# A change to a kernel

A Trainium2 kernel in Tile. Each change is traced through the code before it is run; then its result is given, and at the end why.

## The inputs

From the reference program:

~~~python
kernel_name = 'mk_seq_postln_d4_jaxref_r8_31d799'
~~~

The reference program's inputs, by name, type and shape:

~~~text
L0_attn_x: float32 [8, 256, 256]
L0_attn_wq: float32 [256, 256]
L0_attn_wk: float32 [256, 64]
L0_attn_wv: float32 [256, 64]
L0_attn_wo: float32 [256, 256]
L0_ffn_gate_w: float32 [32, 256]
L0_ffn_gate_bias: float32 [32]
L0_ffn_fc1_w: float32 [128, 256]
L0_ffn_fc2_w: float32 [256, 128]
L0_ffn_w1: float32 [32, 128, 128]
L0_ffn_w2: float32 [32, 128, 128]
L0_ffn_shared_up_w: float32 [512, 256]
L0_ffn_shared_down_w: float32 [256, 512]
L1_attn_Wq: float32 [2048, 256]
L1_attn_Wk: float32 [2048, 256]
L1_attn_Wv: float32 [2048, 256]
L1_attn_Wo: float32 [256, 2048]
L1_attn_gq: float32 [128]
L1_attn_gk: float32 [128]
L1_ffn_w_router: float32 [256, 128]
L1_ffn_w_gate: float32 [256, 1024]
L1_ffn_w_up: float32 [256, 1024]
L1_ffn_w_down: float32 [128, 256]
L1_ffn_amplitudes: float32 [128, 8, 2]
L1_ffn_expert_scale: float32 [128]
L1_ffn_shared_w_gate: float32 [256, 256]
L1_ffn_shared_w_up: float32 [256, 256]
L1_ffn_shared_w_down: float32 [256, 256]
L2_attn_Wu: float32 [256, 256]
L2_attn_bu: float32 [256]
L2_attn_Wv: float32 [256, 256]
L2_attn_bv: float32 [256]
L2_attn_Wg1: float32 [64, 256]
L2_attn_bg1: float32 [64]
L2_attn_Wg2: float32 [256, 64]
L2_attn_bg2: float32 [256]
L2_attn_conv_w: float32 [256, 1, 3]
L2_attn_conv_b: float32 [256]
L2_ffn_w_gate: float32 [256, 1024]
L2_ffn_w_up: float32 [256, 1024]
L2_ffn_w_down: float32 [1024, 256]
L3_attn_Wq: float32 [256, 512]
L3_attn_Wk: float32 [256, 128]
L3_attn_Wv: float32 [256, 64]
L3_attn_Wo: float32 [256, 256]
L3_attn_lq1: float32 [16, 16]
L3_attn_lq2: float32 [16, 16]
L3_attn_lk1: float32 [16, 16]
L3_attn_lk2: float32 [16, 16]
L3_attn_rms_w: float32 [16]
L3_ffn_gate: float32 [256, 32]
L3_ffn_gate_up_proj: float32 [32, 256, 192]
L3_ffn_down_proj: float32 [32, 96, 256]
~~~

## The kernel

This version passes the check below. Parts that the changes do not touch are left out, as marked.

~~~python
import math
from contextlib import ExitStack
from functools import partial
import concourse.bass as bass
import concourse.bass_types as bass_types
import concourse.tile as tile
from concourse import mybir
from concourse._compat import with_exitstack
F32 = mybir.dt.float32
BF16 = mybir.dt.bfloat16
I32 = mybir.dt.int32
U32 = mybir.dt.uint32
AF = mybir.ActivationFunctionType
ALU = mybir.AluOpType
AX = mybir.AxisListType
P = 128
NB = 8
T = 256
D = 256
BLK = 512
NBLK = NB * T // BLK
LN_EPS = 1e-5
NEG = -1e30
# ... lines 24 to 30 stand in the diff
PHASES = ("attn0", "ffn0", "attn1", "ffn1", "attn2", "ffn2", "attn3", "ffn3")
class Model:
    def __init__(self, ctx, tc, ins, out):
        self.tc, self.nc, self.ins, self.out = tc, tc.nc, ins, out
        nc = self.nc
        self.const = ctx.enter_context(tc.tile_pool(name="const", bufs=1, side="left"))
        self.small = ctx.enter_context(tc.tile_pool(name="small", bufs=4, side="left"))
        self.psum = ctx.enter_context(
            tc.tile_pool(name="psum", bufs=2, space=bass.MemoryType.PSUM)
        )
        self.n_ev = 0
        self.rows, self.outs = (
            [
                nc.dram_tensor(f"{x}{g}", (n * P, D), F32, kind="Internal").ap()
                for g, n in enumerate(TILES)
            ]
            for x in ("rows", "outs")
# ... lines 48 to 57 stand in the diff
        c = self.const
        self.X = [c.tile([P, 2, D], F32, name=f"X{b}", tag=f"X{b}") for b in range(NB)]
        self.xT = [c.tile([P, 2, BLK], F32, name=f"xT{k}", tag=f"xT{k}") for k in range(NBLK)]
        self.ident = c.tile([P, P], F32, name="ident")
        nc.sync.dma_start(out=self.ident, in_=ins["c_ident"])
        for b in range(NB):
            (nc.sync if b % 2 == 0 else nc.scalar).dma_start(
                out=self.X[b], in_=ins["x"][b].rearrange("(t p) d -> p t d", p=P)
# ... lines 66 to 69 left out
        nc.vector.tensor_copy(self.identb, self.ident)
# ... lines 71 to 73 left out
        self.one32 = c.tile([P, 32], F32, name="one32")
        nc.vector.memset(self.one32, 1.0)
        self.nhalf = c.tile([P, 16], F32, name="nhalf")
        nc.gpsimd.memset(self.nhalf, -0.5)
    def ps(self, tag):
        return self.psum.tile([P, 512], F32, tag=tag, name=f"ps_{tag}")
# ... lines 80 to 83 left out
    def after(self, *call):
        self.left.append(call)
    def copy(self, out, in_):
        self.n_ev += 1
        if self.n_ev % 2:
            self.nc.vector.tensor_copy(out, in_)
        else:
            self.nc.scalar.copy(out, in_)
    def load(self, pool, name, shape, split=1):
        t = pool.tile(list(shape), F32, name=f"w_{name}", tag=f"w_{name}", bufs=1)
        src = self.ins[name]
        if split == 1:
            self.nc.sync.dma_start(out=t, in_=src)
        else:
            step = shape[1] // split
            for i in range(split):
                s = slice(i * step, (i + 1) * step)
                self.nc.sync.dma_start(out=t[:, s], in_=src[:, s])
        return t
# ... lines 103 to 114 left out
        pt = self.ps("t").rearrange("p (c t) -> p c t", c=2)
# ... lines 116 to 123 left out
    def residual(self, b, y):
        r = self.small.tile([P, 2, D], F32, tag="res", name="res", bufs=2)
        self.nc.vector.tensor_tensor(r, y, self.X[b], ALU.add)
        return r
# ... lines 128 to 132 left out
    def moments(self, r):
        nc = self.nc
        st = self.small.tile([P, 2, 6], F32, tag="bnst", name="bnst")
        mv = self.small.tile([P, 2, 2], F32, tag="bnmv", name="bnmv")
        rstd = self.small.tile([P, 2], F32, tag="rstd", name="rstd")
        for t in range(2):
            nc.vector.bn_stats(st[:, t, :], r[:, t, :])
            nc.vector.bn_aggr(mv[:, t, :], st[:, t, :])
        self.rsqrt(rstd, mv[:, :, 1], 1.0, LN_EPS)
        return mv, rstd
    def normed(self, b, r, mv, rstd):
        for t in range(2):
            self.nc.vector.tensor_scalar(
                self.X[b][:, t, :], r[:, t, :], mv[:, t, 0:1], rstd[:, t : t + 1],
                ALU.subtract, ALU.mult,
            )
    def norm_done(self, b, last=None):
        if self.last if last is None else last:
            self.nc.sync.dma_start(
                out=self.out[b].rearrange("(t p) d -> p t d", p=P), in_=self.X[b]
            )
        else:
            self.transpose_x(b)
# ... lines 156 to 161 left out
        sm = self.small.tile([P, 4], F32, tag="sm", name="sm")
# ... lines 163 to 174 left out
    def top_mask(self, mask, vals, pad, k, n, fill):
        nc = self.nc
        m8 = self.small.tile([P, 8], F32, tag="m8", name="m8")
        nc.vector.max(m8, vals)
        if k < 8:
            nc.vector.memset(m8[:, k:], pad)
        rep = self.small.tile([P, n + 8 - k], F32, tag=f"rep{n}", name="rep")
        nc.vector.match_replace(rep, m8, vals, fill)
        nc.vector.tensor_tensor(mask, rep[:, :n], vals[:, :n], ALU.not_equal)
# ... lines 184 to 194 left out
    def attn0(self, w, act, start=False, beside_then=None):
# ... lines 196 to 206 left out
        qTs, kTs, E, pT = {}, {}, {}, {}
# ... lines 208 to 286 left out
            e = act.tile([P, 2, 4, P], BF16, tag="E", name="E")
# ... lines 288 to 294 left out
        def weights(b):
            qT, kT, o = qTs[b // 2], kTs[b // 2], (b % 2) * T
            for i, (kc, qc) in enumerate(((0, 0), (0, 1), (1, 1))):
# ... lines 298 to 312 left out
                for s in range(4):
                    p = act.tile([P, 4, P], F32, tag=f"pT{i}{s}", name="pT")
                    nc.scalar.activation(p.rearrange("p h q -> p (h q)"), ps[s], AF.Exp)
                    if kc == qc:
                        nc.gpsimd.affine_select(
                            p, p, pattern=[[0, 4], [1, P]], compare_op=ALU.is_ge, fill=0.0,
                            base=0, channel_multiplier=-1,
# ... lines 320 to 322 left out
        def finish(b):
            V, t0 = Vs[(b // 2) % 2], 2 * (b % 2)
            oS = act.tile([P, 2, 4, P], F32, tag="oS", name="oS")
            for qc in range(2):
# ... lines 327 to 334 left out
                self.copy(oS[:, qc].rearrange("p h q -> p (h q)"), o)
                yield 0.9 * (qc + 1)
            att = act.tile([P, 2, D], F32, tag="att", name="att")
            for qc in range(2):
                pt = self.ps("t").rearrange("p (h s d) -> p h s d", h=4, s=4)
                for h in range(4):
                    nc.tensor.transpose(
                        pt[:, h].rearrange("p s d -> p (s d)"), oS[:, qc, h, :], self.ident
# ... lines 343 to 345 left out
                nc.vector.tensor_tensor(
                    att[:, qc, :].rearrange("p (s h d) -> p h s d", s=4, h=4),
                    pt[:, :, :, 0:16],
                    ri.unsqueeze(3).to_broadcast([P, 4, 4, 16]),
# ... lines 350 to 353 left out
            for t in range(2):
                for c in range(2):
                    nc.tensor.transpose(
                        pt[:, c, t * P : (t + 1) * P], att[:, t, c * P : (c + 1) * P], self.ident
                    )
            aT = act.tile([P, 2, T], F32, tag="aT", name="aT")
            self.copy(aT, pt)
# ... lines 361 to 365 left out
                        y[:, t, :], aT[:, c, t * P : (t + 1) * P], w["wo"][:, c, :],
                        start=(c == 0), stop=(c == 1),
                    )
            r = self.residual(b, y)
# ... lines 370 to 384 stand in the diff
                try:
# ... lines 386 to 391 stand in the diff
        first = project(0)
        for _ in first:
            pass
        ahead = None
        prev = maxima(0)
        for _ in range(3):
            next(prev)
        for b in range(NB):
            nxt = None
            if b + 1 < NB:
                if (b + 1) % 2 == 0 and ahead is not None:
                    drain(ahead)
                nxt = maxima(b + 1)
            if b % 2 == 0 and b // 2 + 1 < NBLK:
                ahead = project(b // 2 + 1)
                beside.append(ahead)
            next(prev, None)
            mine = weights(b)
            for i in range(3):
                if nxt is not None:
                    next(nxt)
                    fill(2.2)
                if i == 0:
                    spread(b)
                next(mine)
# ... lines 417 to 423 stand in the diff
        rms = self.load(keep, "a3_rms_w", [P, 1])
        l = pool.tile([P, 4, 256], F32, name="w_l", tag="w_l")
        for i, x in enumerate(("lq1", "lk1", "lq2", "lk2")):
            self.nc.sync.dma_start(out=l[:, i, :], in_=self.ins[f"a3_{x}"].to_broadcast([P, 256]))
        return dict(
            l=l,
            wq=self.load(pool, "a3_wq", [P, 2, 1024], split=2),
            wk=self.load(pool, "a3_wk", [P, 2, 512]),
# ... lines 432 to 438 left out
    def attn3(self, w, act, keep, start=False, beside=None):
# ... lines 440 to 443 left out
        for i in range(2):
            pr = l[:, 2 * i, :]
            nc.vector.tensor_tensor(pr, pr, l[:, 2 * i + 1, :], ALU.mult)
            sm = act.tile([P, 16], F32, tag=f"lsm{i}", name="lsm", bufs=1)
            nc.vector.tensor_reduce(sm, pr.rearrange("p (h d) -> p h d", d=16), AX.X, ALU.add)
            nc.scalar.activation(sm, sm, AF.Exp)
            e.append(sm)
# ... lines 451 to 462 left out
        def project(b):
            if start:
                self.transpose_x(b)
            xT = self.xT[b // 2][:, :, (b % 2) * T : (b % 2 + 1) * T]
            qT = act.tile([P, 8, T], F32, tag="qT", name="qT")
            kT = act.tile([P, 2, T], F32, tag="kT", name="kT")
            def turn(out, wt, i, tab):
                ps = self.ps("t")[:, :T]
                for c in range(2):
                    nc.tensor.matmul(
                        ps, wt[:, c, i * P : (i + 1) * P], xT[:, c, :],
                        start=(c == 0), stop=(c == 1),
                    )
                nc.vector.tensor_tensor(out, ps, tab, ALU.mult)
# ... lines 477 to 675 left out
        projections, ends, done = [], [], []
        def step(queue, n=1):
            while n and queue:
                if next(queue[0], StopIteration) is StopIteration:
                    queue.pop(0)
                else:
                    n -= 1
        for _ in project(0):
# ... lines 684 to 687 left out
        for n in range(len(units) + 3):
# ... lines 689 to 691 left out
            if u and u.qc == 0 and u.h0 == 0:
                step(projections, 100)
                if u.b + 1 < NB:
                    projections.append(project(u.b + 1))
# ... lines 696 to 704 left out
            next(halves, None)
            step(projections, 2 if u and u.qc == 0 else 1)
            step(ends)
            next(halves, None)
            next(halves, None)
            step(others)
            if at(2):
                at(2).turned()
# ... lines 713 to 719 stand in the diff
        ones = act.tile([P, P], BF16, tag="r_ones", name="r_ones", bufs=1)
# ... lines 721 to 783 stand in the diff
        return expert
    def scatter(self, rows, slots, source):
        n, K = slots.shape[1:]
        views = bass_types.dram_disjoint_views(rows, n * K)
        for t in range(n):
            for k in range(K):
# ... lines 790 to 796 stand in the diff
    def ffn0_load(self, pool, keep):
        return dict(
            gate=self.load(pool, "f0_gate", [P, 2, 32]),
            bias=self.load_row(pool, "f0_bias", 32),
            fc1=self.load(pool, "f0_fc1", [P, 2, P]),
            behind=self.load(pool, "c_behind", [P, P]),
            iota=self.load(pool, "c_iota", [P, 33]),
            up=self.load(pool, "f0_up", [P, 2, 512]),
# ... lines 805 to 817 stand in the diff
                    lg[:, t, :], x(t, c), w["gate"][:, c, :], start=(c == 0), stop=(c == 1)
                )
        sc = act.tile([P, n, 32], F32, tag="r_sc", name="r_sc", bufs=1)
        nc.scalar.activation(sc, lg, AF.Sigmoid)
        sb = act.tile([P, n, 32], F32, tag="r_sb", name="r_sb", bufs=1)
        nc.vector.tensor_tensor(
# ... lines 824 to 842 stand in the diff
                nc.vector.max(top[:, t, e, :], sb[:, t, 8 * e : 8 * e + 8])
            if t % 4 == 3:
# ... lines 845 to 853 stand in the diff
            sb.rearrange("p t (g e) -> p (t g) e", e=8),
# ... lines 855 to 888 stand in the diff
        hs = act.tile([P, 4, BLK], F32, tag="hs", name="hs", bufs=1)
        for m in range(4):
            pu = self.ps("a" if m % 2 else "s")
            for c in range(2):
                nc.tensor.matmul(
# ... lines 894 to 900 stand in the diff
        for i in range(2):
            y = self.ps("o").rearrange("p (t d) -> p t d", t=2)
            for t in range(2):
                cols = slice((2 * i + t) * P, (2 * i + t + 1) * P)
                for m in range(4):
                    nc.tensor.matmul(
                        y[:, t, :], hs[:, m, cols], w["down"][:, m, :],
                        start=(m == 0), stop=(m == 3),
                    )
            X = self.X[2 * blk + i]
            nc.vector.tensor_tensor(X, y, X, ALU.add)
# ... lines 912 to 1031 stand in the diff
                    self.transpose_x(b)
            for _ in self.ffn0_sort(w, 0, act, keep):
                pass
        sort = self.ffn0_sort(w, 1, act, keep)
# ... lines 1036 to 1044 stand in the diff
        put = self.ffn0_combine(w, 0, keep)
# ... lines 1046 to 1054 stand in the diff
        return self.ffn0_combine(w, 1, keep)
    def attn1_load(self, pool):
        w = {x: self.load(pool, f"a1_{x}", [P, 2, 2048], split=2) for x in ("wq", "wk", "wv")}
        w["gq"] = self.load(pool, "a1_gq", [P, 1])
        w["gk"] = self.load(pool, "a1_gk", [P, 1])
        return w
    def attn1(self, w, act, beside, then, start=False):
        nc = self.nc
        eps = 1e-5
        w["wo"] = self.load(act, "a1_wo", [P, 16, D], split=2)
        gqk = act.tile([P, 1], F32, tag="gqk", name="gqk", bufs=1)
        nc.vector.tensor_tensor(gqk, w["gq"], w["gk"], ALU.mult)
        attTs, ends = {}, []
        class Unit:
            def __init__(u, b, g):
                u.b, u.g = b, g
                u.cols = slice(512 * g, 512 * g + 512)
# ... lines 1072 to 1077 left out
            def project(u, which, t):
                ps = self.ps("a")
                for c in range(2):
                    nc.tensor.matmul(
                        ps, self.xt(u.b, t, c), w[which][:, c, u.cols],
# ... lines 1083 to 1085 left out
            def squares(u, ps, out):
                sq = act.tile([P, 4, P], F32, tag="sq", name="sq")
                nc.scalar.activation(sq.rearrange("p h d -> p (h d)"), ps, AF.Square)
# ... lines 1089 to 1123 left out
            def scores(u, qc, h0):
# ... lines 1125 to 1132 left out
                sc = self.ps("s").rearrange("p (j k) -> p j k", k=nk)
# ... lines 1134 to 1160 left out
            def turn_weights(u, h0):
                u.pT = []
                for h in (h0, h0 + 1):
                    pt = self.ps("t")
                    nc.tensor.transpose(pt[:, 0:P], u.p[0][:, h, :], self.ident)
                    for i in range(2):
                        nc.tensor.transpose(
                            pt[:, (i + 1) * P : (i + 2) * P],
                            u.p[1][:, h, i * P : (i + 1) * P], self.ident,
                        )
                    pT = act.tile([P, 3 * P], F32, tag="pT", name="pT", bufs=4)
                    self.copy(pT, pt[:, : 3 * P])
                    u.pT.append(pT)
            def weigh(u, h0):
                o = self.ps("o").rearrange("p (h t) -> p h t", h=2)
                for j, pT in enumerate(u.pT):
                    hd = slice((h0 + j) * P, (h0 + j + 1) * P)
# ... lines 1178 to 1185 left out
                self.copy(attTs[u.b][:, 4 * u.g + h0 : 4 * u.g + h0 + 2, :], o)
        def finish(b):
# ... lines 1188 to 1195 left out
            r = self.residual(b, y)
            m = self.moments(r)
            yield
            self.normed(b, r, *m)
            yield
            self.norm_done(b)
            yield
# ... lines 1203 to 1209 stand in the diff
        others = [beside]
        if start:
            for b in range(NB):
                self.transpose_x(b)
# ... lines 1214 to 1249 left out
    def ffn1_load(self, pool):
        return dict(
# ... lines 1252 to 1255 left out
            up=self.load(pool, "f1_up", [P, 2, 1024], split=2),
            down=self.load(pool, "f1_down", [P, D]),
# ... lines 1258 to 1261 left out
    def ffn1_router(self, w, blk, act):
        nc = self.nc
        lg = self.ps("o").rearrange("p (t e) -> p t e", t=4)
# ... lines 1265 to 1270 left out
        pr = act.tile([P, 4, P + 4], F32, tag="r_pr", name="r_pr")
# ... lines 1272 to 1277 left out
        sm = self.small.tile([P, 4], F32, tag="sm", name="sm")
# ... lines 1279 to 1288 left out
        pt = self.ps("t")
# ... lines 1290 to 1307 left out
        sm = act.tile([P, 1], F32, tag="m_sm", name="m_sm", bufs=1)
# ... lines 1309 to 1362 left out
        def turn():
            blk, t, pm, m = ms.pop(0)
            nc.tensor.transpose(pm[:, t * P : (t + 1) * P], m, self.ident)
            if t < 3:
                return
            mT = act.tile([P, 4, P], F32, tag="mT", name="mT")
            self.copy(mT.rearrange("p t q -> p (t q)"), pm)
            for i in range(2):
                y = self.ps("o").rearrange("p (t d) -> p t d", t=2)
                for t in range(2):
                    tt = 2 * i + t
                    nc.tensor.matmul(y[:, t, :], mT[:, tt, :], w["down"], start=True, stop=False)
                    for m in range(2):
                        nc.tensor.matmul(
                            y[:, t, :], hs[blk][:, m, tt * P : (tt + 1) * P],
                            w["sdown"][:, m, :], start=False, stop=(m == 1),
                        )
                self.add_norm(2 * blk + i, y)
# ... lines 1381 to 1408 left out
        zero = act.tile([P, 3, D], F32, tag="zero", name="zero", bufs=1)
        nc.gpsimd.memset(zero, 0.0)
        for rows, tiles in zip(self.rows, TILES):
# ... lines 1412 to 1419 left out
            hT = act.tile([65, BLK], F32, tag=f"hT{i}", name="hT", bufs=1)
# ... lines 1421 to 1512 left out
    def ffn2(self, w, act, start=False):
        nc = self.nc
        H, A, ys = {}, {}, {}
# ... lines 1516 to 1560 left out
        def outputs(n, i):
            blk, half = divmod(n, 2)
# ... lines 1563 to 1586 left out
        ends, n_all = [], 2 * NBLK
        for n in range(n_all + 1):
            chosen = choose(n - 1) if n else iter(())
# ... lines 1590 to 1600 left out
        for x in ends:
            for _ in x:
                pass
    def ffn3_load(self, pool):
        return dict(
            gate=self.load(pool, "f3_gate", [P, 2, 32]),
            behind=self.load(pool, "c_behind", [P, P]),
            iota=self.load(pool, "c_iota", [P, 33]),
            gup=self.load(pool, "f3_gup", [P, 32, 2, 192], split=8),
        )
    def ffn3_sort(self, w, g, act):
        nc = self.nc
        first, n = GROUPS[g]
        n *= 2
        lg = self.ps("t")[:, : n * 32].rearrange("p (t e) -> p t e", e=32)
        for t in range(n):
            for c in range(2):
                nc.tensor.matmul(
                    lg[:, t, :], self.xt(first + t // 2, t % 2, c), w["gate"][:, c, :],
# ... lines 1620 to 1622 left out
        nc.vector.tensor_reduce(nm, lg, AX.X, ALU.max)
        pr = act.tile([P, n, 32], F32, tag="r_pr", name="r_pr", bufs=1)
        nc.vector.tensor_tensor(
            pr, lg, nm.unsqueeze(2).to_broadcast([P, n, 32]), ALU.subtract
# ... lines 1627 to 1630 left out
        idx = act.tile([P, n, 8], U32, tag="r_idx", name="r_idx", bufs=1)
        for t in range(n):
            nc.vector.max(top[:, t, :], pr[:, t, :])
            nc.vector.max_index(idx[:, t, :], top[:, t, :], pr[:, t, :])
            if t % 4 == 3 or t == n - 1:
# ... lines 1636 to 1642 stand in the diff
        wt = self.const.tile([P, n, 4], F32, tag=f"r_w{g}", name="r_w", bufs=1)
        sm = act.tile([P, n], F32, tag="r_sm", name="r_sm", bufs=1)
        nc.vector.tensor_reduce(sm, top[:, :, 0:4], AX.X, ALU.add)
        nc.vector.reciprocal(sm, sm)
        nc.vector.tensor_tensor(
            wt, top[:, :, 0:4], sm.unsqueeze(2).to_broadcast([P, n, 4]), ALU.mult
        )
        self.sorted[g] = wt, slots, expert
        yield
        for i, _ in enumerate(rows):
            if i % 3 != 0:
                yield
    def ffn3_experts(self, w, g, act):
        nc = self.nc
        rows, outs, expert, tiles = self.rows[g], self.outs[g], self.sorted[g][2], TILES[g]
        xg, xT, h, hT, er = {}, {}, {}, {}, {}
        def fetch(j):
            if j >= tiles:
                return
            n = min(3, tiles - j)
            x = act.tile([P, 3, D], F32, tag="xg", name="xg", bufs=4)
            nc.sync.dma_start(
                out=x[:, :n], in_=rows[j * P : (j + n) * P].rearrange("(n p) d -> p n d", p=P)
            )
            for i in range(n):
                xg[j + i] = x[:, i, :]
        def turn(j):
            if j % 3 == 0:
                fetch(j + 6)
            pt = self.ps("t")[:, : 2 * P].rearrange("p (c q) -> p c q", c=2)
            for c in range(2):
                nc.tensor.transpose(pt[:, c, :], xg[j][:, c * P : (c + 1) * P], self.ident)
            xT[j] = act.tile([P, 2, P], F32, tag="xTg", name="xTg", bufs=3)
            nc.vector.tensor_copy(xT[j], pt)
        def up(j):
            er[j] = nc.tensor.value_load(expert[0:1, j : j + 1], min_val=0, max_val=31)
            ps = self.ps("a")[:, :192]
            for c in range(2):
                nc.tensor.matmul(
                    ps, xT[j][:, c, :], w["gup"][:, bass.ds(er[j], 1), c, :].rearrange(
                        "p o f -> p (o f)"
                    ),
                    start=(c == 0), stop=(c == 1),
                )
            sg = act.tile([P, 96], F32, tag="sg", name="sg", bufs=3)
            nc.scalar.activation(sg, ps[:, 0:96], AF.Silu)
            h[j] = act.tile([P, 96], F32, tag="h", name="h", bufs=3)
            nc.vector.tensor_tensor(h[j], sg, ps[:, 96:192], ALU.mult)
        def turn_back(j):
            pt = self.ps("s")[:96, :P]
            nc.tensor.transpose(pt, h[j], self.ident)
            hT[j] = act.tile([96, P], F32, tag="hT", name="hT", bufs=LAG)
            nc.scalar.copy(hT[j], pt)
        def down(j):
            ps = self.ps("o")[:, :D]
            nc.tensor.matmul(
                ps, hT[j], self.down[:, bass.ds(er[j], 1), :].rearrange("p o d -> p (o d)"),
                start=True, stop=True,
            )
            i = j % 3
            if i == 0:
                er["y"] = act.tile([P, 3, D], F32, tag="yg", name="yg", bufs=2)
            y = er["y"]
            nc.scalar.copy(y[:, i, :], ps)
            if i == 2 or j == tiles - 1:
                nc.sync.dma_start(
                    out=outs[(j - i) * P : (j + 1) * P].rearrange("(n p) d -> p n d", p=P),
                    in_=y[:, : i + 1],
                )
# ... lines 1712 to 1723 left out
        first, n = GROUPS[g]
        wt, slots, _ = self.sorted[g]
        ys, rs = {}, {}
# ... lines 1727 to 1730 left out
                ys[t] = act.tile([P, 4, D], F32, tag="yk", name="yk", bufs=4)
# ... lines 1732 to 1753 left out
        self.down = None
# ... lines 1755 to 1764 left out
        for j, _ in enumerate(self.ffn3_experts(w, 0, act)):
# ... lines 1766 to 1772 left out
        put = self.ffn3_combine(0, act)
        for _ in self.ffn3_experts(w, 1, act):
            next(put, None)
        for _ in put:
            pass
        for _ in self.ffn3_combine(1, act):
# ... lines 1779 to 1787 left out
        load = getattr(m, phases[i] + "_load")
# ... lines 1789 to 1839 left out
    turn = (np.arange(16) + 8) % 16
# ... lines 1841 to 1938 left out
~~~

## The check

Each version is built for the chip and then run in the instruction-level simulator with its race detector on. The run must end, and the outputs must be finite and agree with the reference within bounds. A version can fail by a data race, a semaphore race, a deadlock, NaN or inf, wrong values, a read of memory that it has not written, or a refusal by the build. The simulator fills memory that was never written with NaN and refuses most reads of bytes that still belong to an earlier tile. Tile gives a tile its slot at its first write; tiles of one tag take their slots in the order in which the code first writes them, while other ready work may be reordered; a deadlock over slots is found when the kernel is built. The race detector takes semaphore waits and drains, with what follows from them, as order. Queue order serves between TensorE's matmuls and transposes, except in the row-tile case below; on another engine it does not order a compute instruction's write after an earlier compute instruction's read, whatever the distance. It also counts as data races, when nothing orders them, two engines on one PSUM bank and 32-partition quadrant, reads included; two matmuls from different row tiles of one tiling mode into one bank and quadrant; and two Pool instructions in which different Q7 cores both read or both write the same 16 partitions, the cores being counted from each operand's start partition. A wait on an engine's compute instruction covers its earlier compute instructions. Most reads of SBUF or PSUM bytes last written under another tensor's name are refused, padding included.

## Change 1, to the kernel above

~~~diff
--- before.py
+++ after.py
@@ -24,7 +24,8 @@
 GROUPS = ((0, 4), (4, 4))
 GROUPS0 = ((0, 4), (4, 4))
 TILES = [(n * T * 4 + 32 * (P - 1)) // P for _, n in GROUPS]
-TILES0 = [-(-(n * T * 8 + 32 * (P - 1)) // P // 4) * 4 for _, n in GROUPS0]
+TILES0 = [(n * T * 2 + 4 * (P - 1)) // P for _, n in GROUPS0]
+ROW0 = P + 8
 LAG = 8
 COMPUTE = {getattr(mybir.EngineType, x) for x in ("PE", "DVE", "Activation", "Pool")}
 MANUAL = ("ffn0", "attn1", "ffn2", "attn3", "ffn3")
@@ -48,10 +49,10 @@
         )
         self.lrows, self.louts = (
             [
-                nc.dram_tensor(f"{x}{g}", (n * P, P), F32, kind="Internal").ap()
+                nc.dram_tensor(f"{x}{g}", (n * P, d), F32, kind="Internal").ap()
                 for g, n in enumerate(TILES0)
             ]
-            for x in ("lrows", "louts")
+            for x, d in (("lrows", ROW0), ("louts", P))
         )
         self.left = []
         self.sorted, self.sorted0 = {}, {}
@@ -370,15 +371,18 @@
             yield 1.7
             self.norm(b, r)
             if beside_then and b == GROUPS0[0][1] - 1:
-                beside.append(0.3 for _ in beside_then(act))
+                sorting.append(beside_then(act))
             yield 0.5
-        zero = act.tile([P, 4, P], F32, tag="zero", name="zero", bufs=1)
+        zero = act.tile([P, 4, ROW0], F32, tag="zero", name="zero", bufs=1)
         nc.gpsimd.memset(zero, 0.0)
         for rows, tiles in zip(self.lrows, TILES0):
             for i in range(0, tiles, 4):
+                n = min(4, tiles - i)
                 nc.sync.dma_start(
-                    out=rows[i * P : (i + 4) * P].rearrange("(n p) d -> p n d", p=P), in_=zero
-                )
+                    out=rows[i * P : (i + n) * P].rearrange("(n p) d -> p n d", p=P),
+                    in_=zero[:, :n],
+                )
+        sorting = []
         beside = []
         def fill(us):
             while us > 0 and beside:
@@ -386,6 +390,9 @@
                     us -= next(beside[0])
                 except StopIteration:
                     beside.pop(0)
+            for _ in range(2):
+                if sorting and next(sorting[0], sorting) is sorting:
+                    sorting.pop()
         def drain(until):
             while until in beside:
                 fill(0.1)
@@ -417,7 +424,7 @@
                 fill(2.2)
             beside.append(finish(b))
             prev = nxt
-        while beside:
+        while beside or sorting:
             fill(1.0)
     def attn3_load(self, pool, keep):
         wo = self.load(keep, "a3_wo", [P, 2, D])
@@ -713,7 +720,7 @@
             ends += done
             done.clear()
         return ends + others
-    def place(self, w, act, keep, name, idx, n):
+    def place(self, w, act, keep, name, idx, n, E=32, tag="t"):
         nc, K = self.nc, idx.shape[2]
         behind = act.tile([P, P], BF16, tag="r_behind", name="r_behind", bufs=1)
         nc.gpsimd.tensor_copy(behind, w["behind"])
@@ -721,63 +728,60 @@
         nc.gpsimd.memset(ones, 1.0)
         fi = act.tile([P, n, K], F32, tag="r_fi", name="r_fi", bufs=1)
         nc.vector.tensor_copy(fi, idx)
-        one = act.tile([P, n, K, 32], BF16, tag="r_one", name="r_one", bufs=1)
+        one = act.tile([P, n, K, E], BF16, tag="r_one", name="r_one", bufs=1)
         nc.vector.tensor_tensor(
             one.rearrange("p t k e -> p (t k) e"),
-            w["iota"][:, 0:32].unsqueeze(1).to_broadcast([P, K * n, 32]),
-            fi.rearrange("p t k -> p (t k)").unsqueeze(2).to_broadcast([P, K * n, 32]),
+            w["iota"][:, 0:E].unsqueeze(1).to_broadcast([P, K * n, E]),
+            fi.rearrange("p t k -> p (t k)").unsqueeze(2).to_broadcast([P, K * n, E]),
             ALU.is_equal,
         )
         yield
         count, rank = (
-            self.ps("t")[:, : n * 32].rearrange("p (t e) -> p t e", e=32) for _ in range(2)
+            self.ps(tag)[:, : n * E].rearrange("p (t e) -> p t e", e=E) for _ in range(2)
         )
         for x, m in ((count, ones), (rank, behind)):
             for k in range(K):
                 nc.tensor.matmul(x, m, one[:, :, k, :], start=(k == 0), stop=(k == K - 1))
-        upto = act.tile([P, n, 32], F32, tag="r_upto", name="r_upto", bufs=1)
+        upto = act.tile([P, n, E], F32, tag="r_upto", name="r_upto", bufs=1)
         nc.vector.tensor_copy(upto[:, 0, :], count[:, 0, :])
         for t in range(1, n):
             nc.vector.tensor_tensor(upto[:, t, :], count[:, t, :], upto[:, t - 1, :], ALU.add)
-        ti = act.tile([P, 32], I32, tag="r_ti", name="r_ti", bufs=1)
+        ti = act.tile([P, E], I32, tag="r_ti", name="r_ti", bufs=1)
         nc.vector.tensor_scalar(ti, upto[:, n - 1, :], float(P - 1), None, ALU.add)
         slot = upto
         nc.vector.tensor_tensor(slot, rank, upto, ALU.add)
         yield
-        tiles = act.tile([P, 32], F32, tag="r_tiles", name="r_tiles", bufs=1)
-        ends = act.tile([P, 32], F32, tag="r_ends", name="r_ends", bufs=1)
+        tiles = act.tile([P, E], F32, tag="r_tiles", name="r_tiles", bufs=1)
+        ends = act.tile([P, E], F32, tag="r_ends", name="r_ends", bufs=1)
         nc.vector.tensor_scalar(ti, ti, 7, None, ALU.arith_shift_right)
         nc.vector.tensor_copy(tiles, ti)
-        nc.vector.tensor_tensor_scan(ends, self.one32, tiles, 0.0, ALU.mult, ALU.add)
-        base = act.tile([P, 32], F32, tag="r_base", name="r_base", bufs=1)
+        nc.vector.tensor_tensor_scan(ends, self.one32[:, :E], tiles, 0.0, ALU.mult, ALU.add)
+        base = act.tile([P, E], F32, tag="r_base", name="r_base", bufs=1)
         nc.vector.tensor_tensor(base, ends, tiles, ALU.subtract)
         nc.vector.tensor_scalar(base, base, float(P), None, ALU.mult)
         nc.vector.tensor_tensor(
-            slot, slot, base.unsqueeze(1).to_broadcast([P, n, 32]), ALU.add
+            slot, slot, base.unsqueeze(1).to_broadcast([P, n, E]), ALU.add
         )
         yield
         fs = act.tile([P, K, n], F32, tag="r_fs", name="r_fs", bufs=1)
-        yield from self.chosen(act, one, slot, fs)
+        for k in range(K):
+            mine = act.tile([P, n, E], F32, tag="r_pr", name="r_mine", bufs=1)
+            nc.vector.tensor_tensor(mine, one[:, :, k, :], slot, ALU.mult)
+            nc.vector.tensor_reduce(fs[:, k, :], mine, AX.X, ALU.add)
+            if k % 2 == 1 and k < K - 1:
+                yield
         slots = keep.tile([P, n, K], U32, tag=f"{name}_slots", name="r_slots", bufs=1)
         nc.vector.tensor_copy(slots, fs.rearrange("p k t -> p t k"))
         yield
         return one, slots, ends
-    def chosen(self, act, one, x, out):
-        K, n = out.shape[1:]
-        for k in range(K):
-            mine = act.tile([P, n, 32], F32, tag="r_pr", name="r_mine", bufs=1)
-            self.nc.vector.tensor_tensor(mine, one[:, :, k, :], x, ALU.mult)
-            self.nc.vector.tensor_reduce(out[:, k, :], mine, AX.X, ALU.add)
-            if k % 2 == 1 and k < K - 1:
-                yield
-    def tile_experts(self, w, act, keep, name, ends):
-        nc = self.nc
-        past = act.tile([P, 32], F32, tag="r_past", name="r_past", bufs=1)
+    def tile_experts(self, w, act, keep, name, ends, tag="t"):
+        nc, E = self.nc, ends.shape[1]
+        past = act.tile([P, E], F32, tag="r_past", name="r_past", bufs=1)
         nc.vector.tensor_scalar(past, ends, w["iota"][:, 32:33], None, ALU.is_le)
         te = act.tile([P, 1], F32, tag="r_te", name="r_te", bufs=1)
         nc.vector.tensor_reduce(te, past, AX.X, ALU.add)
-        nc.vector.tensor_scalar(te, te, 31.0, None, ALU.min)
-        pt = self.ps("t")[0:1, :P]
+        nc.vector.tensor_scalar(te, te, float(E - 1), None, ALU.min)
+        pt = self.ps(tag)[0:1, :P]
         nc.tensor.transpose(pt, te, self.ident)
         expert = keep.tile([1, P], I32, tag=f"{name}_te", name="r_te", bufs=1)
         nc.vector.tensor_copy(expert, pt)
@@ -790,7 +794,7 @@
                 self.nc.gpsimd.indirect_dma_start(
                     out=views[K * t + k],
                     out_offset=bass.IndirectOffsetOnAxis(ap=slots[:, t, k : k + 1], axis=0),
-                    in_=source(t),
+                    in_=source(t, k),
                     in_offset=None,
                 )
                 yield
@@ -805,13 +809,13 @@
             down=self.load(pool, "f0_down", [P, 4, D]),
             fc2=self.load(keep, "f0_fc2", [P, D]),
         )
-    def ffn0_sort(self, w, g, act, keep):
+    def ffn0_sort(self, w, g, act, keep, tag="a"):
         nc = self.nc
         first, n = GROUPS0[g]
         n *= 2
         def x(t, c):
             return self.xt(first + t // 2, t % 2, c)
-        lg = self.ps("t")[:, : n * 32].rearrange("p (t e) -> p t e", e=32)
+        lg = self.ps(tag)[:, : n * 32].rearrange("p (t e) -> p t e", e=32)
         for t in range(n):
             for c in range(2):
                 nc.tensor.matmul(
@@ -824,19 +828,21 @@
             sb, sc, w["bias"].unsqueeze(1).to_broadcast([P, n, 32]), ALU.add
         )
         yield
-        lat = keep.tile([P, n, P], F32, tag="lat", name="lat", bufs=1)
+        lat = keep.tile([P, n, 2, ROW0], F32, tag="lat", name="lat", bufs=1)
         for i in range(0, n, 4):
-            pl = self.ps("t").rearrange("p (t l) -> p t l", t=4)
+            pl = self.ps(tag).rearrange("p (t l) -> p t l", t=4)
             for t in range(4):
                 for c in range(2):
                     nc.tensor.matmul(
                         pl[:, t, :], x(i + t, c), w["fc1"][:, c, :], start=(c == 0), stop=(c == 1)
                     )
-            nc.scalar.copy(lat[:, i : i + 4, :], pl)
+            for k in range(2):
+                nc.scalar.copy(lat[:, i : i + 4, k, 0:P], pl)
             yield
         top = act.tile([P, n, 4, 8], F32, tag="r_top", name="r_top", bufs=1)
-        gs = act.tile([P, n, 10], F32, tag="r_gs", name="r_gs", bufs=1)
-        pen = act.tile([P, n, 4], F32, tag="r_pen", name="r_pen", bufs=1)
+        gs = act.tile([P, n, 8], F32, tag="r_gs", name="r_gs", bufs=1)
+        best = act.tile([P, n, 8], F32, tag="r_best", name="r_best", bufs=1)
+        idx = act.tile([P, n, 8], U32, tag="r_idx", name="r_idx", bufs=1)
         nc.vector.memset(gs, NEG)
         for t in range(n):
             for e in range(4):
@@ -845,9 +851,14 @@
                 yield
         nc.vector.tensor_tensor(gs[:, :, 0:4], top[:, :, :, 0], top[:, :, :, 1], ALU.add)
         for t in range(n):
-            self.top_mask(pen[:, t, :], gs[:, t, :], NEG, 2, 4, -3e30)
-            if t % 4 == 3:
-                yield
+            nc.vector.max(best[:, t, :], gs[:, t, :])
+            nc.vector.max_index(idx[:, t, :], best[:, t, :], gs[:, t, :])
+        yield
+        one, slots, ends = yield from self.place(
+            w, act, keep, f"f0{g}", idx[:, :, 0:2], n, E=4, tag=tag
+        )
+        pen = act.tile([P, n, 4], F32, tag="r_pen", name="r_pen", bufs=1)
+        nc.vector.tensor_tensor(pen, one[:, :, 0, :], one[:, :, 1, :], ALU.add)
         nc.vector.tensor_scalar(pen, pen, -NEG, NEG, ALU.mult, ALU.add)
         nc.vector.tensor_tensor(
             sb.rearrange("p t (g e) -> p (t g) e", e=8),
@@ -855,34 +866,34 @@
             pen.rearrange("p t g -> p (t g)").unsqueeze(2).to_broadcast([P, 4 * n, 8]),
             ALU.add,
         )
-        best = act.tile([P, n, 8], F32, tag="r_best", name="r_best", bufs=1)
-        idx = act.tile([P, n, 8], U32, tag="r_idx", name="r_idx", bufs=1)
+        expert = self.tile_experts(w, act, keep, f"f0{g}", ends, tag=tag)
+        yield
+        cw = act.tile([P, n, 32], F32, tag="cw", name="cw", bufs=1)
         for t in range(n):
-            nc.vector.max(best[:, t, :], sb[:, t, :])
-            nc.vector.max_index(idx[:, t, :], best[:, t, :], sb[:, t, :])
+            self.top_mask(cw[:, t, :], sb[:, t, :], NEG, 8, 32, -3e30)
             if t % 4 == 3:
                 yield
-        one, slots, ends = yield from self.place(w, act, keep, f"f0{g}", idx, n)
-        rows = self.scatter(self.lrows[g], slots, lambda t: lat[:, t, :])
-        next(rows)
-        expert = self.tile_experts(w, act, keep, f"f0{g}", ends)
-        next(rows)
-        yield
-        wk = act.tile([P, 8, n], F32, tag="r_wk", name="r_wk", bufs=1)
-        for _ in self.chosen(act, one, sc, wk):
-            next(rows)
-            yield
+        nc.vector.tensor_tensor(cw, cw, sc, ALU.mult)
         sm = act.tile([P, n], F32, tag="r_sm", name="r_sm", bufs=1)
-        wt = keep.tile([P, n, 8], F32, tag=f"f0{g}_w", name="r_w", bufs=1)
-        nc.vector.tensor_reduce(sm, wk.rearrange("p k t -> p t k"), AX.X, ALU.add)
+        nc.vector.tensor_reduce(sm, cw, AX.X, ALU.add)
         nc.vector.reciprocal(sm, sm)
         nc.vector.tensor_scalar(sm, sm, 2.5, None, ALU.mult)
-        nc.vector.tensor_tensor(
-            wt, wk.rearrange("p k t -> p t k"), sm.unsqueeze(2).to_broadcast([P, n, 8]), ALU.mult
-        )
-        self.sorted0[g] = wt, slots, expert
-        for _ in rows:
-            yield
+        nc.vector.tensor_tensor(cw, cw, sm.unsqueeze(2).to_broadcast([P, n, 32]), ALU.mult)
+        yield
+        for k in range(2):
+            mine = act.tile([P, n, 32], F32, tag="r_cm", name="r_cm", bufs=1)
+            nc.vector.tensor_tensor(
+                mine.rearrange("p t (g e) -> p t g e", e=8),
+                cw.rearrange("p t (g e) -> p t g e", e=8),
+                one[:, :, k, :].unsqueeze(3).to_broadcast([P, n, 4, 8]),
+                ALU.mult,
+            )
+            nc.vector.tensor_reduce(
+                lat[:, :, k, P:], mine.rearrange("p t (g e) -> p t e g", e=8), AX.X, ALU.add
+            )
+        yield
+        self.sorted0[g] = slots, expert
+        yield from self.scatter(self.lrows[g], slots, lambda t, k: lat[:, t, k, :])
     def ffn0_shared(self, w, blk, act):
         nc = self.nc
         xT = self.xT[blk]
@@ -894,7 +905,7 @@
                     pu, w["up"][:, c, m * P : (m + 1) * P], xT[:, c, :],
                     start=(c == 0), stop=(c == 1),
                 )
-            relu = act.tile([P, BLK], F32, tag="relu", name="relu")
+            relu = act.tile([P, BLK], F32, tag="relu", name="relu", bufs=3)
             nc.scalar.activation(relu, pu, AF.Relu)
             nc.vector.tensor_tensor(hs[:, m, :], relu, relu, ALU.mult)
             yield
@@ -912,120 +923,119 @@
             yield
     def ffn0_experts(self, w1, w2, g, act):
         nc = self.nc
-        rows, outs, expert = self.lrows[g], self.louts[g], self.sorted0[g][2]
+        rows, outs, expert = self.lrows[g], self.louts[g], self.sorted0[g][1]
         tiles = TILES0[g]
-        xg, xT, h, hT, er, ys = {}, {}, {}, {}, {}, {}
-        def tiles_of(dram, j):
-            return dram[j * P : (j + 4) * P].rearrange("(n p) d -> p n d", p=P)
+        xg, xT, h, er, wc, acc = {}, {}, {}, {}, {}, {}
         def fetch(j):
             if j < tiles:
-                xg[j] = act.tile([P, 4, P], F32, tag="xg", name="xg", bufs=4)
-                nc.sync.dma_start(out=xg[j], in_=tiles_of(rows, j))
+                n = min(2, tiles - j)
+                x = act.tile([P, 2, ROW0], F32, tag="xg", name="xg", bufs=4)
+                nc.sync.dma_start(
+                    out=x[:, :n], in_=rows[j * P : (j + n) * P].rearrange("(n p) d -> p n d", p=P)
+                )
+                for i in range(n):
+                    xg[j + i] = x[:, i, :]
         def turn(j):
-            if j % 4 == 0:
-                fetch(j + 8)
-            pt = self.ps("t")[:, : 2 * P]
-            for i in range(2):
-                nc.tensor.transpose(
-                    pt[:, i * P : (i + 1) * P], xg[j - j % 4][:, j % 4 + i, :], self.ident
-                )
-            xT[j] = act.tile([P, 2 * P], F32, tag="xTg", name="xTg", bufs=3)
+            if j % 2 == 0:
+                fetch(j + 4)
+            e = nc.scalar.value_load(expert[0:1, j : j + 1], min_val=0, max_val=3)
+            wc[j] = act.tile([P, 8, P], F32, tag="wc", name="wc", bufs=2)
+            nc.scalar.copy(
+                wc[j].rearrange("p e f -> p (e f)"),
+                w1[:, bass.ds(e, 1), :].rearrange("p o f -> p (o f)"),
+            )
+            pt = self.ps("a")[:, :P]
+            nc.tensor.transpose(pt, xg[j][:, :P], self.ident)
+            xT[j] = act.tile([P, P], F32, tag="xTg", name="xTg", bufs=3)
             nc.vector.tensor_copy(xT[j], pt)
-        def up(j):
-            ps = self.ps("a")[:, : 2 * P]
-            for i in range(2):
-                er[j + i] = nc.tensor.value_load(
-                    expert[0:1, j + i : j + i + 1], min_val=0, max_val=31
-                )
-                cols = slice(i * P, (i + 1) * P)
+        def up(s):
+            j, half = divmod(s, 2)
+            ps = self.ps("s")
+            for i in range(4):
                 nc.tensor.matmul(
-                    ps[:, cols], xT[j][:, cols],
-                    w1[:, bass.ds(er[j + i], 1), :].rearrange("p o f -> p (o f)"),
+                    ps[:, i * P : (i + 1) * P], wc[j][:, 4 * half + i, :], xT[j],
                     start=True, stop=True,
                 )
-            h[j] = act.tile([P, 2 * P], F32, tag="hg", name="hg", bufs=3)
-            nc.scalar.activation(h[j], ps, AF.Relu)
-        def turn_back(j):
-            pt = self.ps("s")[:, : 2 * P]
-            for i in range(2):
-                cols = slice(i * P, (i + 1) * P)
-                nc.tensor.transpose(pt[:, cols], h[j][:, cols], self.ident)
-            hT[j] = act.tile([P, 2 * P], F32, tag="hT", name="hT", bufs=3)
-            nc.scalar.activation(hT[j], pt, AF.Square)
-        def down(j):
-            ps = self.ps("o")[:, : 2 * P]
-            for i in range(2):
-                cols = slice(i * P, (i + 1) * P)
+            relu = act.tile([P, BLK], F32, tag="relu", name="relu", bufs=3)
+            nc.scalar.activation(relu, ps, AF.Relu)
+            h[s] = act.tile([P, BLK], F32, tag="hg", name="hg", bufs=3)
+            nc.gpsimd.tensor_tensor(h[s], relu, relu, ALU.mult)
+        def down(s):
+            j, half = divmod(s, 2)
+            if half == 0:
+                er[j] = nc.tensor.value_load(expert[0:1, j : j + 1], min_val=0, max_val=3)
+                acc[j] = act.tile([P, P], F32, tag="yg", name="yg", bufs=3)
+            ps = self.ps("t")
+            for i in range(4):
+                k = (4 * half + i) * P
                 nc.tensor.matmul(
-                    ps[:, cols], hT[j][:, cols],
-                    w2[:, bass.ds(er[j + i], 1), :].rearrange("p o f -> p (o f)"),
+                    ps[:, i * P : (i + 1) * P], h[s][:, i * P : (i + 1) * P],
+                    w2[:, bass.ds(er[j], 1), k : k + P].rearrange("p o f -> p (o f)"),
                     start=True, stop=True,
                 )
-            i = j % 4
-            if i == 0:
-                ys[0] = act.tile([P, 4, P], F32, tag="yg", name="yg", bufs=2)
-            y = ys[0]
-            nc.vector.tensor_copy(y[:, i : i + 2, :].rearrange("p n d -> p (n d)"), ps)
-            if i == 2:
-                nc.sync.dma_start(out=tiles_of(outs, j - 2), in_=y)
+            for i in range(4):
+                c = xg[j][:, P + 4 * half + i : P + 4 * half + i + 1]
+                y = ps[:, i * P : (i + 1) * P]
+                if half == 0 and i == 0:
+                    nc.vector.tensor_scalar(acc[j], y, c, None, ALU.mult)
+                else:
+                    nc.vector.scalar_tensor_tensor(acc[j], y, c, acc[j], ALU.mult, ALU.add)
+            if half == 1:
+                nc.sync.dma_start(out=outs[j * P : (j + 1) * P], in_=acc[j])
         fetch(0)
-        fetch(4)
-        for j in range(0, tiles + 6, 2):
-            for i, f in ((0, turn), (2, up), (4, turn_back), (6, down)):
-                if 0 <= j - i < tiles:
-                    f(j - i)
+        fetch(2)
+        turn(0)
+        for s in range(2 * tiles + 2):
+            if s < 2 * tiles:
+                up(s)
+            if s % 2 == 0 and s // 2 + 1 < tiles:
+                turn(s // 2 + 1)
+            if s >= 2:
+                down(s - 2)
             yield
     def ffn0_combine(self, w, g, keep):
         nc = self.nc
         first, n = GROUPS0[g]
-        wt, slots, _ = self.sorted0[g]
+        slots, _ = self.sorted0[g]
         ys = {}
-        def rest(b, y):
-            r = self.residual(b, y)
-            m = self.moments(r)
-            yield
-            self.normed(b, r, *m)
-            yield
-            self.norm_done(b)
-            yield
         for t in range(2 * n + 1):
-            i = t - 1
             if t < 2 * n:
-                ys[t] = keep.tile([P, 8, P], F32, tag="yk", name="yk", bufs=3)
-            if i >= 0:
-                acc = keep.tile([P, P], F32, tag="acc", name="acc", bufs=2)
-            for k in range(8):
-                if t < 2 * n:
+                ys[t] = keep.tile([P, 2, P], F32, tag="yk", name="yk", bufs=3)
+                for k in range(2):
                     nc.gpsimd.indirect_dma_start(
                         out=ys[t][:, k, :], out_offset=None, in_=self.louts[g],
                         in_offset=bass.IndirectOffsetOnAxis(ap=slots[:, t, k : k + 1], axis=0),
                     )
-                if i >= 0:
-                    s = wt[:, i, k : k + 1]
-                    if k == 0:
-                        nc.vector.tensor_scalar(acc, ys[i][:, k, :], s, None, ALU.mult)
-                    else:
-                        nc.vector.scalar_tensor_tensor(
-                            acc, ys[i][:, k, :], s, acc, ALU.mult, ALU.add
-                        )
+                    yield
+            i = t - 1
+            if i < 0:
+                continue
+            acc = keep.tile([P, P], F32, tag="acc", name="acc", bufs=2)
+            nc.vector.tensor_tensor(acc, ys[i][:, 0, :], ys[i][:, 1, :], ALU.add)
+            yield
+            pt = self.ps("t")[:, :P]
+            nc.tensor.transpose(pt, acc, self.ident)
+            yT = keep.tile([P, P], F32, tag=f"yT{i % 2}", name="yT", bufs=1)
+            nc.vector.tensor_copy(yT, pt)
+            ys["T", i % 2] = yT
+            yield
+            if i % 2 == 1:
+                b = first + i // 2
+                y = self.ps("o").rearrange("p (t d) -> p t d", t=2)
+                for j in range(2):
+                    nc.tensor.matmul(y[:, j, :], ys["T", j], w["fc2"], start=True, stop=True)
+                r = self.residual(b, y)
+                m = self.moments(r)
                 yield
-            if i >= 0:
-                pt = self.ps("t")[:, :P]
-                nc.tensor.transpose(pt, acc, self.ident)
-                yT = keep.tile([P, P], F32, tag=f"yT{i % 2}", name="yT", bufs=1)
-                nc.vector.tensor_copy(yT, pt)
-                ys["T", i % 2] = yT
+                self.normed(b, r, *m)
                 yield
-                if i % 2 == 1:
-                    y = self.ps("o").rearrange("p (t d) -> p t d", t=2)
-                    for j in range(2):
-                        nc.tensor.matmul(
-                            y[:, j, :], ys["T", j], w["fc2"], start=True, stop=True
-                        )
-                    yield from rest(first + i // 2, y)
+                self.norm_done(b)
+                yield
     def ffn0(self, w, act, keep, start=False):
-        w1 = self.load(act, "f0_w1", [P, 32, P], split=4)
-        w2 = self.load(act, "f0_w2", [P, 32, P], split=4)
+        w1, w2 = (
+            self.load(act, x, [P, 32, P], split=4).rearrange("p (g e) f -> p g (e f)", g=4)
+            for x in ("f0_w1", "f0_w2")
+        )
         if 0 not in self.sorted0:
             if start:
                 for b in range(NB):
@@ -1036,9 +1046,7 @@
         for blk in range(2):
             for _ in self.ffn0_shared(w, blk, act):
                 next(sort, None)
-                next(sort, None)
         for _ in self.ffn0_experts(w1, w2, 0, act):
-            next(sort, None)
             next(sort, None)
         for _ in sort:
             pass
@@ -1046,9 +1054,7 @@
         for blk in range(2, 4):
             for _ in self.ffn0_shared(w, blk, act):
                 next(put, None)
-                next(put, None)
         for _ in self.ffn0_experts(w1, w2, 1, act):
-            next(put, None)
             next(put, None)
         for _ in put:
             pass
@@ -1203,7 +1209,7 @@
         def step():
             while ends and next(ends[0], StopIteration) is StopIteration:
                 ends.pop(0)
-            for _ in range(3):
+            for _ in range(1):
                 if others and next(others[0], StopIteration) is StopIteration:
                     others.pop(0)
                     then()
@@ -1636,7 +1642,7 @@
                 yield
         one, slots, ends = yield from self.place(w, act, self.const, f"f3{g}", idx[:, :, 0:4], n)
         rows = self.scatter(
-            self.rows[g], slots, lambda t: self.X[first + t // 2][:, t % 2, :]
+            self.rows[g], slots, lambda t, k: self.X[first + t // 2][:, t % 2, :]
         )
         next(rows)
         expert = self.tile_experts(w, act, self.const, f"f3{g}", ends)
~~~

### Trace

1. The hunks in order.
 - `TILES0` becomes `(n*T*2 + 4*(P-1))//P`, and `ROW0 = 136`. `lrows` rows are 136 wide; `louts` rows stay 128.
 - attn0: `zero` is [P,4,136] with a partial last store. The sort moves from `beside` to a new list `sorting`, stepped twice per `fill`.
 - `place` and `tile_experts` take `E` and `tag`; `chosen` is inlined; `source(t, k)`.
 - `ffn0_sort`: PSUM tag "a", `lat` [P,8,2,136], places by group (K=2, E=4), then `cw`, `r_cm` and the coefficient columns.
 - `ffn0_shared`: `relu` has bufs=3.
 - `ffn0_experts`: `wc` copied through a ScalarE register; tags a, s, t; `h` squared on Pool; `acc` on VectorE.
 - `ffn0_combine`: two gathers per token tile. `ffn0`: regrouped weights, one `next` per step. attn1 `step`: `range(1)`. ffn3: lambda takes `k`.

2. Tile count. (4·256·2 + 508)//128 = 2556//128 = 19. Four groups share 2048 entries, so the sum of ceilings is at most floor(2556/128) = 19, and no slot reaches row 2432. Zeroing runs i = 0, 4, 8, 12, 16 with n = 4, 4, 4, 4, 3, so all 19 tiles are filled. The fetches read them as 0..1, ..., 18 (n=1). The count fits exactly.

3. Names and closures in attn0. `sorting = []` stands after `finish` is defined, but `finish` runs only in the loop below it. The append happens at b == 3, after `self.norm(b, r)`, so the sort reads xT after it is issued. `while beside or sorting: fill(1.0)` steps `sorting` even when `beside` is empty, so the scatter is fully issued before attn0 ends.

4. Group choice. `gs` is [P,8,8], memset to NEG, and columns 0:4 are written. `max` and `max_index` over 8 values give the two groups in `idx[:, :, 0:2]`. In `place`, `one` is [P,8,2,4]; count and rank are [P,32] views of two banks of tag "a". Each is a two-matmul group, start at k=0 and stop at k=1, and both are read by `upto` and `slot` before the next yield. Does `one` with a stride through k stay legal as the moving operand? It is [P,8,4], dim 0 partitions, then two element steps. `self.one32[:, :E]` matches `tiles` [P,4]. The `fs` loop with K=2 makes no yield; with K=4 it yields once, as the removed `chosen` did.

5. Expert mask. `pen` = 1 or 0 becomes 0 or -1e30 and is added to `sb`. Two groups leave 16 live experts. `top_mask(cw, sb, NEG, 8, 32, ...)` has k=8, so no padding memset and `rep` is [P,32], fully written by `match_replace`. `cw` is mask times `sc`, normalised and scaled by 2.5, the weights of the old `wt`.

6. Coefficient columns. Is a tensor with three free dims accepted? `mine`, `cw` and the broadcast `one` are [P,8,4,8]; attn0 already runs a VectorE op with [P,4,4,16] operands including a broadcast of the same rank. The reduce views `mine` as p t e g and sums g into `lat[:, :, k, P:]`, [P,8,8]. Column P+e of copy k holds the weight of expert e in group k. `lat` columns 0:128 come from two `scalar.copy` per k over i = 0 and 4, so all 136 columns exist before `scatter` reads `lat[:, t, k, :]`. `lat` has bufs=1 and the second sort's first write waits for group 0's scatters, which are already issued.

7. Weight orientation. `w1` as [P,4,1024] and `bass.ds(e, 1)` give group e's eight [l, f] blocks, copied by ScalarE into `wc`. `matmul(ps, wc[..], xT)` computes wc.T @ xT = [f, token], since the Trainium skill's tensor engine page gives lhsT.T @ rhs. So `h` needs no transpose, and `down` gives [token, d] with w2 rows f. k = (4·half+i)·128 and the column P+4·half+i name the same expert. Index order agrees.

8. PSUM writes in `up` and `down`: four start/stop matmuls in disjoint columns of one bank. The PSUM page says `first_mm` clears bits and not data, and nothing accumulates across them, so no sum is lost. `scalar_tensor_tensor` takes one PSUM tensor, one SBUF tensor and an SBUF pointer. Pool's `tensor_tensor` reads and writes only SBUF, all from partition 0.

9. Slots by hand, tiles = 19, s = 0..39. s=0: up(0), turn(1). s=2: up(2), turn(2), down(0). Middle s=20: up(20), turn(11), down(18). Last: s=38 down(36), s=39 down(37), which stores tile 18.
 `hg` bufs=3: up(s) takes the slot of h[s-3], read by down(s-3) at step s-1. `wc` bufs=2: wc[j] at s=2j-2 replaces wc[j-2], last read at up(2j-3). `xg` bufs=4 pairs: fetch(j+4) at s=2j-2 replaces tiles j-4 and j-3, whose last coefficient read is down(2j-5) at s=2j-3. Every releasing access is issued first, so no slot cycle forms here. `yg` bufs=3 likewise.

10. The sort's tag "a" in attn0. Could a generator there hold both "a" banks across a yield? The lines that allocate attn0's scores and projections are left out. The sort itself holds none across its yields: `lg` is consumed by the Sigmoid and each `pl` by its copies before the next yield.

11. attn1 pacing. `ffn0_combine(w,1)` now yields 16 + 16 + 12 = 44 times; norm_done for batches 4, 5, 6, 7 falls on the 13th, 24th, 35th and 44th `next`. Formerly 92 yields at three per step put them at steps 10, 17, 24, 31. With four units per batch, batch 7 starts at unit 28, so the earlier passing version needed more than one step per unit. At two steps per unit the deadlines are 32, 40, 48, 56, less a short lookahead, and 13, 24, 35, 44 fit. The `step` calls are in left-out lines, so the exact margin stays open.

12. Combine and space. Both gathers of `ys[t]` precede its read one trip later; all 19 `louts` tiles are stored before the combine is issued, and Tile orders the DRAM accesses. Space falls: `yk` 12288 to 3072, `r_one` 4096 to 128, `hT` gone; against `wc` 8192, `lat` +4608 and `hg` +3072.

13. Weighing. No printed line yields a fault. The residual risks are the "a" banks in attn0 and the attn1 pacing, both resting on unseen lines. The riskiest new access is the coefficient read `xg[j][:, P + 4 * half + i ...]` long after the fetch; step 9's slot count closes it, and step 6 shows who writes those bytes. The forecast is a pass.

Verdict before the run: it passes the check (chance of passing: 79 in 100).

### Result

The version passed the check. It also gave the right result on a Trainium2 chip.

## Why change 1 passed

A near version deadlocked:

~~~text
DeadlockException: Deadlock detected!
Tile ps_a_5824 (needed by I-5825, InstMatmult from kernel.py::1017) is waiting for a slot of tag 'a' of pool 'psum' (bufs=2); all of that tag's slots are held by ps_a_5790, ps_a_5813.
If the tiles on a line above must be live at the same time, raise bufs= for their tag or give some of them another tag.
  line 1941, in kernel: with tile.TileContext(nc) as tc:
~~~

From that version to this one:

~~~diff
--- before.py
+++ after.py
@@ -1014,5 +1014,5 @@
             nc.vector.tensor_tensor(acc, ys[i][:, 0, :], ys[i][:, 1, :], ALU.add)
             yield
-            pt = self.ps("a")[:, :P]
+            pt = self.ps("t")[:, :P]
             nc.tensor.transpose(pt, acc, self.ident)
             yT = keep.tile([P, P], F32, tag=f"yT{i % 2}", name="yT", bufs=1)
~~~

One place where a single word breaks this version is the PSUM tag of `ffn0_combine`'s transpose. The combine is a generator woven into other code: `ffn0_shared`, `ffn0_experts` and, once `return self.ffn0_combine(w, 1, keep)` hands it on, likely attn1's `step()`. Every PSUM tag has `bufs=2`, so its `pt` must use a tag whose two slots are not both held where the generator is resumed.

The passing line is `pt = self.ps("t")[:, :P]`, drained by `nc.vector.tensor_copy(yT, pt)` before the next yield. The printed "t" users beside it also drain at once: `turn_weights` copies `pt` in its loop, and `down` in `ffn0_experts` reads `ps` before returning.

The near version differs only in `self.ps("a")`. Its message says `ps_a_5824`, needed by I-5825, an `InstMatmult` from line 1017, waits for tag 'a' while `ps_a_5790` and `ps_a_5813` hold both slots. By the diff's numbering that matmult is the combine's transpose. The holders are likely attn1's: `project` there takes `self.ps("a")`. The message does not name their writers, and the schedule between is not printed. The "a" users printed in ffn0 that run beside the combine, in `ffn0_shared` and in `turn` of `ffn0_experts`, drain theirs before a yield.

The rule comes from the message: tiles live together need enough slots in their tag.

The trace in hindsight. The forecast was right, but its reasons miss the place that the near version breaks. Steps 2, 4, 6, 7 and 9 closed the real arithmetic: 19 tiles, operand shapes, weight order, slot reuse. Step 10 asked the right kind of question, whether both "a" banks could be held, but only for the sort inside attn0; no step asked which PSUM tag the combine takes, or what attn1 holds while the combine runs beside it. Step 11 looked at that overlap for pacing alone. Steps 10 and 11 rest on left-out lines, and two steps per unit is a guess. The pass settles that neither the sort's "a" tiles nor the pacing fails the check; the real margin in attn1 stays unknown.

To carry over. When a generator that allocates PSUM tiles is rewritten and run between the steps of another phase, check for each of its tags whether that phase can hold all `bufs` slots at the point where the generator is resumed, and not only that the generator drains its own tile before it yields.
